# A change to a kernel

A Trainium2 kernel in raw Bass. Each change is traced through the code before it is run; then its result is given, and at the end why.

## The inputs

From the reference program:

~~~python
kernel_name = 'mk_sandwich_d1_jaxref_r8_91a45b'
~~~

The reference program's inputs, by name, type and shape:

~~~text
L0_attn_hidden_states: float32 [4, 512, 512]
L0_attn_q_codes: int32 [512, 4096]
L0_attn_q_scales: float32 [4, 4096]
L0_attn_k_codes: int32 [512, 1024]
L0_attn_k_scales: float32 [4, 1024]
L0_attn_v_codes: int32 [512, 1024]
L0_attn_v_scales: float32 [4, 1024]
L0_attn_o_codes: int32 [4096, 512]
L0_attn_o_scales: float32 [32, 512]
L0_ffn_gate_w: int32 [1376, 512]
L0_ffn_gate_s: float32 [1376]
L0_ffn_up_w: int32 [1376, 512]
L0_ffn_up_s: float32 [1376]
L0_ffn_down_w: int32 [512, 1376]
L0_ffn_down_s: float32 [512]
~~~

## The kernel

This version passes the check below. Parts that the changes do not touch are left out, as marked.

~~~python
from contextlib import ExitStack
import concourse.bass as bass
from concourse import mybir
F32 = mybir.dt.float32
F16 = mybir.dt.float16
I32 = mybir.dt.int32
ALU = mybir.AluOpType
ACT = mybir.ActivationFunctionType
AX = mybir.AxisListType.X
P = 128
NB, S, D = 4, 512, 512
NH, NKV, HD = 32, 8, 128
GS = 128
HG = NH // NKV
KT = D // P
TT = S // P
NT = NB * TT
UNITS = NKV * NB
QW, KW = HG * HD, HD
GW = QW + 2 * KW
DFF = 1376
FT = -(-DFF // P)
FLAST = DFF - (FT - 1) * P
EPS = 1e-5
X_UP = 16.0
W_UP = 1024.0
P_UP = 4096.0
O_UP = 16.0
H_DOWN = 1.0 / 16.0
QK_UP = 16.0
SCORE_SCALE = float(HD) ** -0.5 / (QK_UP * QK_UP)
MASKED = 32768.0
# ... lines 33 to 37 left out
PW = 1280
# ... lines 39 to 41 left out
START = ("K", "V", "Q0", "Q1", "Q2", "Q3")
def sequence(slots):
    return tuple(x for pieces in slots for x in ("O0", "O1", "O2") + pieces + ("O3",))
def made(U, r, h, slots, back=0):
# ... lines 46 to 48 left out
    for piece in slots[h - back]:
        if piece[0] in "KVQ":
            at = names.index(piece)
            upto = [name for name in names[:at + 1] if name[0] in "KVQ"]
            result.append((U + 1, 1 - r, piece, at % 2, pieces_before(U) + len(upto),
                           act_before(U) + sum(map(act_takes, upto))))
    return result
def pieces_before(U):
    return len(START) * (U + 1)
def outs_before(U):
    return 16 * U - 4
def act_takes(piece):
    return 1 if piece == "V" else 2
def act_before(U):
    return 11 * (U + 1)
def rope_index(V, piece):
    return 5 * V + (0 if piece == "K" else 1 + int(piece[1]))
def after(eng, sem, value):
    if isinstance(value, int) and value <= 0:
        return
# ... lines 69 to 75 stand in the diff
        def sem(name):
            return ctx.enter_context(nc.semaphore(name))
        def psum(name, shape):
            return ctx.enter_context(nc.psum_tensor(name, shape, F32))
        def sb(name, shape, dt, where=ctx):
            return where.enter_context(nc.sbuf_tensor(name, shape, dt))
        ps_s = psum("ps_s", [P, 3, 512])
        ps_o = psum("ps_o", [P, 512])
        ps_t = psum("ps_t", [P, 2, 512])
# ... lines 85 to 89 left out
        ffn_w = sb("ffn_w", [P, 2 * KT * DFF + FT * D], F16)
        gate_w = ffn_w[:, 0:KT * DFF].rearrange("p (k f) -> p k f", k=KT)
        up_w = ffn_w[:, KT * DFF:2 * KT * DFF].rearrange("p (k f) -> p k f", k=KT)
        down_w = ffn_w[:, 2 * KT * DFF:].rearrange("p (k d) -> p k d", k=FT)
        xs = ffn_w[:, 0:2 * NT * D].bitcast(F32).rearrange("p (t d) -> p t d", d=D)
        gate_f = sb("gate_f", [P, FT], F32)
        up_f = sb("up_f", [P, FT], F32)
        down_f = sb("down_f", [P, D], F32)
        ident = sb("ident", [P, P], F32)
        stats = sb("stats", [P, 4, 6], F32)
        mv = sb("mv", [P, 4, 2], F32)
        ve = sb("ve", [P, 4], F32)
        rstd = sb("rstd", [P, 4], F32)
# ... lines 103 to 107 left out
        w_hi = sb("w_hi", [P, 2 * KT, GW], F16, att)
        w_lo = sb("w_lo", [P, 2 * KT, GW], F16, att)
        wo = sb("wo", [P, 2 * HG, D], F16, att)
        wo_scale = sb("wo_scale", [P, NH, KT], F32, att)
        w_code = sb("w_code", [P, 2, GW], I32, att)
        w_scale = sb("w_scale", [P, 2, GW], F32, att)
        o_code = sb("o_code", [P, 2, D], I32, att)
        w_val = sb("w_val", [P, GW], F32, att)
# ... lines 116 to 121 left out
        prob = sb("prob", [P, 2, PW], F32, att)
# ... lines 123 to 128 left out
        mask_f = sb("mask_f", [P, P], F32, att)
        big_id = sb("big_id", [P, P], F16, att)
        mask = sb("mask", [P, P], F16, att)
        neg_max = sb("neg_max", [P, 2, TT], F32, att)
        exp_bias = sb("exp_bias", [P, 2, TT], F32, att)
        exp_sum = sb("exp_sum", [P, 2, TT], F32, att)
        inv_sum = sb("inv_sum", [P, 2, TT], F32, att)
        att.close()
        silu = sb("silu", [P, 2, S], F32)
        hid = sb("hid", [P, 2, S], F32)
        h_hi = sb("h_hi", [P, FT, S], F16)
# ... lines 140 to 145 stand in the diff
        o_in = [sem("o_in0"), sem("o_in1")]
        ffn_in = sem("ffn_in")
        sc_in = sem("sc_in")
        res_in = [sem("res_in0"), sem("res_in1")]
        out_dma = [sem(f"out_dma{i}") for i in range(TT)]
        pool_passed = sem("pool_passed")
        sp_passed = sem("sp_passed")
        half_set = sem("half_set")
        y_zero = sem("y_zero")
        sc_cv = sem("sc_cv")
        mask_set = sem("mask_set")
# ... lines 157 to 162 stand in the diff
        xt_lo = sem("xt_lo")
        w_cent = sem("w_cent")
        w_prod = sem("w_prod")
        w_hid = sem("w_hid")
        w_lod = sem("w_lod")
        o_cent = sem("o_cent")
        piece_ps = sem("piece_ps")
        piece_act = sem("piece_act")
# ... lines 171 to 181 left out
        t_ps = sem("t_ps")
# ... lines 183 to 197 left out
        m_xhi = sem("m_xhi")
        m_xlo = sem("m_xlo")
        g_ps = sem("g_ps")
        u_ps = sem("u_ps")
        silu_done = sem("silu_done")
        hid_done = sem("hid_done")
        h_hid = sem("h_hid")
        h_lod = sem("h_lod")
# ... lines 206 to 211 stand in the diff
            def load_x(b):
                sp.dma_start(xs[:, b * TT:(b + 1) * TT, :],
                             x[b].rearrange("(t p) d -> p t d", p=P)).then_inc(x_in[b], 16)
            def load_w(n, buf):
# ... lines 216 to 242 stand in the diff
            for m in range(2):
                load_o(m, m)
            load_w(4, 0)
# ... lines 246 to 256 stand in the diff
                load_o(U + 5, (r + 1) % 2)
            with sp.Fori(0, UNITS // 2 - 1) as p:
                for r in range(2):
                    unit(2 * p + r, r)
            def load_res(t):
                after(sp, m_res, t - 1)
                sp.dma_start(xres[:, t % 2, :], x[t // TT, (t % TT) * P:(t % TT + 1) * P, :]).then_inc(res_in[t % 2], 16)
            sp.wait_ge(rot_sum, 5 * UNITS)
            for t in range(TT):
                load_res(t)
            for c in range(NB):
# ... lines 268 to 270 left out
                for i in range(TT):
                    t = c * TT + i
                    sp.wait_ge(out_rdy, t + 1)
                    sp.dma_start(out[t // TT, (t % TT) * P:(t % TT + 1) * P, :], z[:, i, :]).then_inc(out_dma[i], 16)
            for i in range(TT):
                sp.wait_ge(out_dma[i], 16 * NB)
        @block.gpsimd
        def _(pool):
            pool.memset(minus_half[:, :], -0.5).then_inc(half_set, 1)
            pool.wait_ge(half_set, 1)
# ... lines 281 to 288 stand in the diff
                pool.wait_ge(w_cent, n - KT + 1)
                pool.tensor_tensor(w_val[:, :], w_val[:, :], w_scale[:, buf, :], ALU.mult).then_inc(w_prod, 1)
            def rotate(V, vpar, piece, acted, taken):
                buf = rope_index(vpar, piece) % 2
                pool.wait_ge(piece_act, acted)
                pool.tensor_tensor(swap[:, buf, :], swap[:, buf, :], sin[:, :], ALU.mult).then_inc(sin_done, 1)
                pool.wait_ge(piece_dve, taken)
                pool.wait_ge(sin_done, rope_index(V, piece) + 1)
                pool.tensor_tensor(rot[:, buf, :], rot[:, buf, :], swap[:, buf, :], ALU.add).then_inc(rot_sum, 1)
            def normalise(n, hp):
                pool.wait_ge(inv_done, n + 1)
                pool.sem_inc(pool_passed)
                for group in GROUPS:
                    for i in group:
                        a = P_AT[i]
                        t = prob[:, hp, a:a + (i + 1) * P]
                        pool.tensor_scalar(t, t, inv_sum[:, hp, i:i + 1], P_UP, ALU.mult, ALU.mult).then_inc(norm_done, 1)
# ... lines 306 to 326 stand in the diff
            full = (FT - 1) * P
            pool.dma_start(down_w[:, 0:FT - 1, :], down_t[0:full, :].rearrange("(k p) f -> p k f", p=P)).then_inc(ffn_in, 16)
            pool.dma_start(down_w[0:FLAST, FT - 1, :], down_t[full:DFF, :]).then_inc(ffn_in, 16)
            def power(q):
                pool.wait_ge(m_ve, q + 1)
                pool.tensor_tensor(rstd[:, q % 4:q % 4 + 1], ve[:, q % 4:q % 4 + 1], minus_half[:, 0:1],
                                   ALU.pow).then_inc(m_rstd, 1)
            def unit(U, r, slots, last=False, first=False):
                for h in range(HG):
                    if not (first and h == 0):
# ... lines 337 to 339 left out
                    if not (last and h == HG - 1):
                        normalise(U * HG + h + 1, (h + 1) % 2)
# ... lines 342 to 347 left out
            unit(0, 0, FULL, first=True)
            unit(1, 1, FULL)
            with pool.Fori(1, UNITS // 2 - 1) as p:
                for r in range(2):
                    unit(2 * p + r, r, FULL)
            unit(UNITS - 2, 0, FULL)
            unit(UNITS - 1, 1, LAST, last=True)
            for q in range(2 * TT, 3 * NT):
                power(q)
        @block.scalar
# ... lines 358 to 364 stand in the diff
                act.activation(flat(wo[:, bass.ds(m & (2 * HG - 1), 1), :]), o_code[:, buf, :], ACT.Copy,
                               bias=-8.0).then_inc(o_cent, 1)
            def xt_high(b):
                for t in range(b * TT, (b + 1) * TT):
                    act.wait_ge(xt_ps, t + 1)
                    act.activation(x_hi[:, :, t * P:(t + 1) * P],
                                   ps_t[:, t % 2, :].rearrange("p (k c) -> p k c", k=KT),
                                   ACT.Copy, scale=X_UP).then_inc(xt_hi, 1)
            def rope_high(V, vpar, piece):
                buf = rope_index(vpar, piece) % 2
                if piece == "K":
                    dst = k_hi[:, vpar, :]
                    after(act, s_ps, (V - 1) * HG * NG)
                else:
                    dst = q_hi[:, int(piece[1]), :]
                    after(act, s_ps, ((V - 1) * HG + int(piece[1]) + 1) * NG)
                act.wait_ge(rot_sum, rope_index(V, piece) + 1)
                act.activation(dst, rot[:, buf, :], ACT.Copy).then_inc(rot_hi, 1)
            def take(V, vpar, piece, bank, n):
                act.wait_ge(piece_ps, n + 1)
                if piece == "V":
                    after(act, ot_ps, (V - 1) * HG)
                    act.activation(v_hi[:, vpar, :], ps_p[:, bank, :], ACT.Copy,
                                   scale=1.0 / (X_UP * W_UP)).then_inc(piece_act, 1)
                else:
                    buf = rope_index(vpar, piece) % 2
                    after(act, rot_sum, rope_index(V, piece) - 1)
                    act.activation(swap[0:64, buf, :], ps_p[64:128, bank, :], ACT.Copy).then_inc(piece_act, 1)
                    act.activation(swap[64:128, buf, :], ps_p[0:64, bank, :], ACT.Copy).then_inc(piece_act, 1)
            def start_piece(j):
                take(0, 0, START[j], j % 2, j)
                if j and START[j - 1] != "V":
                    rope_high(0, 0, START[j - 1])
            def exps(n, hp):
                act.wait_ge(bias_done, n + 1)
                after(act, t_ps, (n - 1) * NG)
                for group in GROUPS:
                    for i in group:
                        bank, col = S_AT[i]
                        w = (i + 1) * P
                        act.activation(prob[:, hp, P_AT[i]:P_AT[i] + w], ps_s[:, bank, col:col + w], ACT.Exp,
                                       bias=exp_bias[:, hp, i:i + 1], scale=SCORE_SCALE,
                                       accum_out=exp_sum[:, hp, i:i + 1]).then_inc(exp_done, 1)
            def pt_high(n, g):
                act.wait_ge(t_ps, n * NG + g + 1)
                after(act, ot_ps, n)
                for i in GROUPS[g]:
                    bank, col = T_AT[i]
                    act.activation(pt_hi[:, 0:i + 1, i * P:(i + 1) * P],
                                   ps_t[:, bank, col:col + (i + 1) * P].rearrange("p (j c) -> p j c", j=i + 1),
                                   ACT.Copy).then_inc(pt_hid, 1)
            def ot_high(n, hp):
                act.wait_ge(ot_ps, n + 1)
                after(act, o_ps, (n - 1) * KT)
                act.activation(ot_hi[:, hp, :], ps_o[:, :], ACT.Copy, scale=O_UP / P_UP).then_inc(ot_hid, 1)
            def xn_high(t, bank):
# ... lines 421 to 454 stand in the diff
                    if h == 3 and not last:
                        after(act, o_ps, outs_before(U) + 4)
                        o_centre(U + 4, r % 2)
                    pt_high(n, 0)
                    if h == 2 and not last:
                        act.wait_ge(piece_ps, pieces_before(U))
                        w_high(U + 5)
                    pt_high(n, 1)
                    pt_high(n, 2)
                    if not (first and h == 0):
# ... lines 465 to 467 left out
                    if not (last and h == HG - 1):
                        exps(n + 1, (h + 1) % 2)
                    for V, vpar, piece, bank, taken, acted in made(U, r, h, slots):
                        take(V, vpar, piece, bank, taken - 1)
                    for piece in slots[h]:
                        if piece[0] == "X":
                            xn_high(int(piece[1]), ps_p[:, sequence(slots).index(piece) % 2, :])
                    ot_high(n, h % 2)
            unit(0, 0, FULL, first=True)
            unit(1, 1, FULL)
# ... lines 478 to 487 stand in the diff
                act.wait_ge(hid_done, j + 1)
                after(act, d_ps, c * TT)
                act.activation(h_hi[0:rows, f, :], hid[0:rows, j % 2, :], ACT.Copy).then_inc(h_hid, 1)
            for c in range(NB):
                for f in range(FT):
                    j = c * FT + f
                    rows = P if f < FT - 1 else FLAST
                    if c + 1 < NB and f in (4, 6, 8, 10):
                        xn_high((c + 1) * TT + (f - 4) // 2, ps_t[:, 1, :])
                    act.wait_ge(g_ps, j + 1)
                    after(act, hid_done, j - 1)
                    act.activation(silu[0:rows, j % 2, :], gu_bank[2 * (j % 2)][0:rows, :], ACT.Silu,
                                   scale=gate_f[0:rows, f:f + 1]).then_inc(silu_done, 1)
                    if f:
                        hidden_high(c, f - 1)
                hidden_high(c, FT - 1)
        @block.tensor
        def _(pe):
# ... lines 506 to 512 stand in the diff
                    mm.then_inc(xt_ps, 1)
            def project(V, piece, bank):
                a = QW if piece == "K" else int(piece[1]) * HD
                w0 = ((V >> 2) & 1) * KT
                x0 = (V & (NB - 1)) * S
                for k in range(KT):
                    wh, wl = flat(w_hi[:, bass.ds(w0 + k, 1), a:a + HD]), flat(w_lo[:, bass.ds(w0 + k, 1), a:a + HD])
                    xh, xl = x_hi[:, k, bass.ds(x0, S)], x_lo[:, k, bass.ds(x0, S)]
# ... lines 521 to 524 left out
            def project_v(V, bank):
                w0 = ((V >> 2) & 1) * KT
                x0 = (V & (NB - 1)) * S
                a = QW + KW
                for i in range(TT):
                    o = ps_p[:, bank, i * HD:(i + 1) * HD]
                    for k in range(KT):
                        wh, wl = flat(w_hi[:, bass.ds(w0 + k, 1), a:a + HD]), flat(w_lo[:, bass.ds(w0 + k, 1), a:a + HD])
                        xh, xl = x_hi[:, k, bass.ds(x0 + i * P, P)], x_lo[:, k, bass.ds(x0 + i * P, P)]
# ... lines 534 to 537 left out
            def output(U, h, hp, nt, bank):
                w = flat(wo[:, bass.ds(((U >> 2) & 1) * HG + h, 1), nt * P:(nt + 1) * P])
                pe.matmul(ps_p[:, bank, :], w, ot_hi[:, hp, :], start=True, stop=False)
                pe.matmul(ps_p[:, bank, :], w, ot_lo[:, hp, :], start=False, stop=True).then_inc(o_ps, 1)
            def scores(n, U, upar, h, g):
                if g == 0:
                    pe.wait_ge(rot_lo, rope_index(U, f"Q{h}") + 1)
                    after(pe, exp_done, n * TT)
                for i in GROUPS[g]:
# ... lines 547 to 553 left out
                    mm = pe.matmul(ps_s[:, bank, col + i * P:col + w], big_id[:, :], mask[:, :],
                                   start=False, stop=True)
                mm.then_inc(s_ps, 1)
            def transposes(n, hp, g):
                pe.wait_ge(norm_done, n * TT + DONE[g])
                after(pe, pt_lod, n * TT + DONE[0] if g == 2 else n * TT)
                for i in GROUPS[g]:
                    bank, col = T_AT[i]
                    for j in range(i + 1):
                        mm = pe.transpose(ps_t[:, bank, col + j * P:col + (j + 1) * P],
                                          prob[:, hp, P_AT[i] + j * P:P_AT[i] + (j + 1) * P], ident[:, :])
                mm.then_inc(t_ps, 1)
            def attend(n, U, upar):
                pe.wait_ge(pt_lod, (n + 1) * TT)
                pe.wait_ge(piece_dve, pieces_before(U - 1) + 2)
                after(pe, ot_lod, n)
# ... lines 570 to 576 left out
            def turn_y(t, bank):
                for k in range(KT):
                    mm = pe.transpose(bank[:, k * P:(k + 1) * P],
                                      y[:, t // TT, k, (t % TT) * P:(t % TT + 1) * P], ident[:, :])
                mm.then_inc(y_ps, 1)
            def turn_xn(t, bank):
                pe.wait_ge(m_xn, t + 1)
                for k in range(KT):
                    mm = pe.transpose(bank[:, k * P:(k + 1) * P], xn[:, t % 2, k * P:(k + 1) * P], ident[:, :])
                mm.then_inc(m_xt, 1)
            def start_piece(j):
                after(pe, piece_dve, j - 1)
                if j == 0:
# ... lines 590 to 607 stand in the diff
                def bank_free():
                    if first and idx < 6:
                        return
                    ahead = (sequence(FULL)[-2:] + names)[idx]
                    if idx < 2:
                        outs, pieces = outs_before(U), pieces_before(U)
                    else:
                        outs = outs_before(U) + sum(q[0] == "O" for q in names[:idx - 1])
                        pieces = pieces_before(U) + sum(q[0] in "KVQ" for q in names[:idx - 1])
                    if ahead[0] == "O":
                        after(pe, o_add, outs)
# ... lines 619 to 624 left out
                def out_tile(n, h, nt):
                    nonlocal idx
                    if not (first and h == 0):
# ... lines 628 to 630 left out
                            output(U - 1, HG - 1, 1, nt, idx % 2)
                        else:
                            pe.wait_ge(o_cent, U + 4)
                            output(U, h - 1, (h - 1) % 2, nt, idx % 2)
                    idx += 1
                for h in range(HG):
                    n = U * HG + h
                    more = not (last and h == HG - 1)
# ... lines 639 to 644 stand in the diff
                        scores(*nxt, 1)
                    out_tile(n, h, 0)
                    out_tile(n, h, 1)
                    if more:
                        scores(*nxt, 2)
                    transposes(n, h % 2, 2)
                    out_tile(n, h, 2)
                    for piece in slots[h]:
# ... lines 653 to 658 left out
                        else:
                            pe.wait_ge(w_lod, U + 5)
# ... lines 661 to 664 left out
            unit(0, 0, FULL, first=True)
# ... lines 666 to 679 left out
            for c in range(NB):
                for f in range(FT):
                    j = c * FT + f
                    rows = P if f < FT - 1 else FLAST
# ... lines 684 to 695 left out
                    after(pe, silu_done, j - 1)
                    after(pe, hid_done, j - 1)
                    for w, bank, done in ((gate_w, 2 * (j % 2), g_ps), (up_w, 2 * (j % 2) + 1, u_ps)):
# ... lines 699 to 704 left out
                for i in range(TT):
                    t = c * TT + i
                    after(pe, z_done, t - 1)
                    if t < 2:
                        pe.wait_ge(o_add, outs)
                    for f in range(FT):
                        rows = P if f < FT - 1 else FLAST
                        w = down_w[0:rows, f, :]
                        if i == 0:
                            pe.wait_ge(h_lod, c * FT + f + 1)
                        pe.matmul(ps_p[:, t % 2, :], h_hi[0:rows, f, i * P:(i + 1) * P], w, start=(f == 0), stop=False)
                        mm = pe.matmul(ps_p[:, t % 2, :], h_lo[0:rows, f, i * P:(i + 1) * P], w,
                                       start=False, stop=(f == FT - 1))
                    mm.then_inc(d_ps, 1)
        @block.vector
        def _(dve):
# ... lines 721 to 748 stand in the diff
                    dve.scalar_tensor_tensor(x_lo[:, :, t * P:(t + 1) * P],
                                             ps_t[:, t % 2, :].rearrange("p (k c) -> p k c", k=KT), X_UP,
                                             x_hi[:, :, t * P:(t + 1) * P], ALU.mult, ALU.subtract).then_inc(xt_lo, 1)
            def take(V, vpar, piece, bank, acted):
                dve.wait_ge(piece_act, acted)
                if piece == "V":
                    dve.scalar_tensor_tensor(v_lo[:, vpar, :], ps_p[:, bank, :], 1.0 / (X_UP * W_UP),
                                             v_hi[:, vpar, :], ALU.mult, ALU.subtract).then_inc(piece_dve, 1)
                else:
                    buf = rope_index(vpar, piece) % 2
                    after(dve, rot_lo, rope_index(V, piece) - 1)
                    dve.tensor_tensor(rot[:, buf, :], ps_p[:, bank, :], cos[:, :], ALU.mult).then_inc(piece_dve, 1)
            def rope_low(V, vpar, piece):
                buf = rope_index(vpar, piece) % 2
                hi, lo = (k_hi[:, vpar, :], k_lo[:, vpar, :]) if piece == "K" else \
                    (q_hi[:, int(piece[1]), :], q_lo[:, int(piece[1]), :])
                dve.wait_ge(rot_hi, rope_index(V, piece) + 1)
                dve.tensor_tensor(lo, rot[:, buf, :], hi, ALU.subtract).then_inc(rot_lo, 1)
            def start_piece(j):
                if j == 0:
                    dve.wait_ge(table_in, 64)
                take(0, 0, START[j], j % 2, sum(map(act_takes, START[:j + 1])))
                if j and START[j - 1] != "V":
                    rope_low(0, 0, START[j - 1])
            def add_output(U, h, nt, bank, n):
                dve.wait_ge(o_ps, n + 1)
                tile = flat(y[:, bass.ds(U & (NB - 1), 1), nt, :])
                scale = wo_scale[:, bass.ds(((U >> 2) & (NKV - 1)) * HG + h, 1), nt]
                dve.scalar_tensor_tensor(tile, ps_p[:, bank, :], scale, tile, ALU.mult, ALU.add).then_inc(o_add, 1)
# ... lines 778 to 783 left out
            def bias(n, hp):
                dve.wait_ge(max_done, (n + 1) * TT)
                after(dve, exp_done, (n - 1) * TT)
                dve.tensor_scalar(exp_bias[:, hp, :], neg_max[:, hp, :], SCORE_SCALE, None, ALU.mult).then_inc(bias_done, 1)
# ... lines 788 to 790 left out
            def pt_low(n, g):
                dve.wait_ge(pt_hid, n * TT + DONE[g])
                for i in GROUPS[g]:
                    bank, col = T_AT[i]
                    dve.tensor_tensor(pt_lo[:, 0:i + 1, i * P:(i + 1) * P],
                                      ps_t[:, bank, col:col + (i + 1) * P].rearrange("p (j c) -> p j c", j=i + 1),
                                      pt_hi[:, 0:i + 1, i * P:(i + 1) * P], ALU.subtract).then_inc(pt_lod, 1)
            def ot_low(n, hp):
                dve.wait_ge(ot_hid, n + 1)
# ... lines 800 to 832 stand in the diff
            step, asked = [0], [0]
            def link(ins):
                step[0] += 1
                ins.then_inc(m_step, 1)
                dve.wait_ge(m_step, step[0])
            def statistics(source):
                q = asked[0] % 4
                asked[0] += 1
                link(dve.bn_stats(stats[:, q, :], source))
                link(dve.bn_aggr(mv[:, q, :], stats[:, q, :]))
                dve.tensor_scalar(ve[:, q:q + 1], mv[:, q, 1:2], EPS, None, ALU.add).then_inc(m_ve, 1)
# ... lines 844 to 846 left out
            def into_rows(t, bank):
# ... lines 848 to 850 left out
                dve.tensor_scalar(rows_of(t), bank.rearrange("p (k c) -> p k c", k=KT), mv[:, q, 0:1],
                                  rstd[:, q:q + 1], ALU.subtract, ALU.mult).then_inc(y_read, 1)
# ... lines 853 to 858 left out
            def to_xn(t, q):
                dve.wait_ge(m_rstd, asked[0])
                after(dve, m_xt, t - 1)
                dve.tensor_scalar(xn[:, t % 2, :].rearrange("p (k c) -> p k c", k=KT), rows_of(t), mv[:, q, 0:1],
                                  rstd[:, q:q + 1], ALU.subtract, ALU.mult).then_inc(m_xn, 1)
            def xn_low(t, bank):
                dve.wait_ge(m_xhi, t + 1)
                dve.scalar_tensor_tensor(x_lo[:, :, t * P:(t + 1) * P], bank.rearrange("p (k c) -> p k c", k=KT), X_UP,
                                         x_hi[:, :, t * P:(t + 1) * P], ALU.mult, ALU.subtract).then_inc(m_xlo, 1)
            def unit(U, r, slots, last=False, first=False):
                names = sequence(slots)
                def out_tile(h, nt):
                    at = [i for i, name in enumerate(names) if name == f"O{nt}"][h]
                    before = outs_before(U) + h * KT + nt
                    if h:
                        add_output(U, h - 1, nt, at % 2, before)
                    elif not first:
                        add_output(U - 1, HG - 1, nt, at % 2, before)
                for h in range(HG):
# ... lines 878 to 894 left out
                    if not (first and h == 0):
                        for V, vpar, piece, bank, taken, acted in made(U, r, h, slots, 1):
                            if piece != "V":
                                rope_low(V, vpar, piece)
                    if more:
                        invert(n + 1, hp)
                    if h == 3 and not last:
                        w_low(U + 5)
# ... lines 903 to 916 left out
            unit(0, 0, FULL, first=True)
# ... lines 918 to 921 left out
            unit(UNITS - 2, 0, FULL)
            unit(UNITS - 1, 1, LAST, last=True)
            for nt in range(KT):
                add_output(UNITS - 1, HG - 1, nt, nt % 2, 4 * UNITS * HG - 4 + nt)
            def hidden_low(c, f):
                j = c * FT + f
                rows = P if f < FT - 1 else FLAST
                dve.wait_ge(h_hid, j + 1)
# ... lines 930 to 936 stand in the diff
                link(dve.tensor_scalar(z[:, i, :], z[:, i, :], mv[:, q, 0:1], rstd[:, q:q + 1],
                                       ALU.subtract, ALU.mult))
                zi = z[:, i, :].rearrange("p (k c) -> p k c", k=KT)
                dve.tensor_tensor(zi, zi, rows_of(t), ALU.add).then_inc(out_rdy, 1)
            for c in range(NB):
                for f in range(FT):
                    j = c * FT + f
                    rows = P if f < FT - 1 else FLAST
# ... lines 945 to 948 left out
                    after(dve, h_lod, j - 1)
                    dve.scalar_tensor_tensor(hid[0:rows, j % 2, :], gu_bank[2 * (j % 2) + 1][0:rows, :],
                                             up_f[0:rows, f:f + 1], silu[0:rows, j % 2, :],
                                             ALU.mult, ALU.mult).then_inc(hid_done, 1)
# ... lines 953 to 958 left out
                hidden_low(c, FT - 1)
                for i in range(TT):
                    t = c * TT + i
                    dve.wait_ge(d_ps, t + 1)
                    after(dve, out_dma[i], 16 * c)
                    dve.tensor_tensor(z[:, i, :], ps_p[:, t % 2, :], down_f[:, :], ALU.mult).then_inc(z_done, 1)
                    dve.wait_ge(z_done, t + 1)
                    finish(t, statistics(z[:, i, :]))
def rope_tables():
    import numpy as np
    f32 = np.float32
    inv = f32(1.0) / f32(10000.0) ** (np.arange(0, HD, 2, dtype=f32) / f32(HD))
    angle = np.arange(S, dtype=f32)[:, None] * inv[None, :]
    up = f32(QK_UP / (X_UP * W_UP))
    cos, sin = np.cos(angle).T * up, np.sin(angle).T * up
    return np.concatenate([cos, cos]).astype(f32), np.concatenate([-sin, sin]).astype(f32)
def halves(a):
# ... lines 976 to 981 stand in the diff
    from concourse.bass_utils import run_bass_kernel_spmd
    given = {k.replace("L0_", "").replace("attn_", "").replace("ffn_", ""): np.asarray(v) for k, v in inputs.items()}
# ... lines 984 to 996 stand in the diff
    }
    arrays = {k: np.ascontiguousarray(v) for k, v in arrays.items()}
    nc = bacc.Bacc("TRN2", target_bir_lowering=False, num_devices=1)
    args = [nc.dram_tensor(k, v.shape, mybir.dt.from_np(v.dtype), kind="ExternalInput").ap() for k, v in arrays.items()]
    out = nc.dram_tensor("out", (NB, S, D), F32, kind="ExternalOutput").ap()
    layer(nc, *args, out)
    return run_bass_kernel_spmd(nc, [arrays], core_ids=[0]).results[0]["out"]
~~~

## The check

Each version is built for the chip and then run in the instruction-level simulator with its race detector on. The run must end, and the outputs must be finite and agree with the reference within bounds. A version can fail by a data race, a semaphore race, a deadlock, NaN or inf, wrong values, a read of memory that it has not written, or a refusal by the build. The simulator fills memory that was never written with NaN and refuses most reads of bytes that still belong to an earlier tile.

## Change 1, to the kernel above

~~~diff
--- before.py
+++ after.py
@@ -69,7 +69,7 @@
     eng.wait_ge(sem, value)
 def flat(ap):
     return ap.rearrange("p a w -> p (a w)")
-def layer(nc, x, q_codes, q_scales, k_codes, k_scales, v_codes, v_scales, o_codes, o_scales,
+def layer(nc, x, w_codes, w_scales, o_codes, o_scales,
           gate_t, gate_s, up_t, up_s, down_t, down_s, cos_t, sin_t, ident_in, mask_in, out):
     ctx = ExitStack()
     with ctx:
@@ -140,6 +140,7 @@
         h_lo = sb("h_lo", [P, FT, S], F16)
         z = sb("z", [P, TT, D], F32)
         x_in = [sem(f"x_in{b}") for b in range(NB)]
+        x0_in = [sem(f"x0_in{i}") for i in range(TT)]
         const_in = sem("const_in")
         table_in = sem("table_in")
         w_in = [sem("w_in0"), sem("w_in1")]
@@ -157,6 +158,7 @@
         ln_stat = sem("ln_stat")
         ln_ve = sem("ln_ve")
         ln_rstd = sem("ln_rstd")
+        ln_first = sem("ln_first")
         ln_done = sem("ln_done")
         xt_ps = sem("xt_ps")
         xt_hi = sem("xt_hi")
@@ -206,6 +208,8 @@
         d_ps = sem("d_ps")
         z_done = sem("z_done")
         out_rdy = sem("out_rdy")
+        def w_product(n):
+            return prob[:, n % 2, 0:GW] if isinstance(n, int) and n < KT else w_val[:, :]
         block = ctx.enter_context(nc.Block())
         @block.sync
         def _(sp):
@@ -216,27 +220,27 @@
                 after(sp, w_prod, n - 1)
                 sp.sem_inc(sp_passed)
                 G, k = (n >> 2) & (NKV - 1), n & (KT - 1)
-                for codes, scales, at, width in ((q_codes, q_scales, 0, QW), (k_codes, k_scales, QW, KW),
-                                                 (v_codes, v_scales, QW + KW, KW)):
-                    sp.dma_start(w_code[:, buf, at:at + width],
-                                 codes[bass.ds(k * P, P), bass.ds(G * width, width)]).then_inc(w_in[buf], 16)
-                    sp.dma_start(w_scale[:, buf, at:at + width],
-                                 scales[bass.ds(k, 1), bass.ds(G * width, width)].to_broadcast([P, width])
-                                 ).then_inc(w_in[buf], 16)
+                sp.dma_start(w_code[:, buf, :],
+                             w_codes[bass.ds(G, 1), bass.ds(k * P, P), :].rearrange("a p w -> p (a w)")
+                             ).then_inc(w_in[buf], 16)
+                sp.dma_start(w_scale[:, buf, :],
+                             w_scales[bass.ds(G, 1), bass.ds(k, 1), :].rearrange("a k w -> (a k) w").to_broadcast([P, GW])
+                             ).then_inc(w_in[buf], 16)
             def load_o(m, buf):
                 after(sp, o_cent, m - 1)
                 sp.sem_inc(sp_passed)
                 H = m & (NH - 1)
                 sp.dma_start(o_code[:, buf, :], o_codes[bass.ds(H * P, P), :]).then_inc(o_in[buf], 16)
-            load_x(0)
+            for i in range(TT):
+                sp.dma_start(xs[:, i, :], x[0, i * P:(i + 1) * P, :]).then_inc(x0_in[i], 16)
             load_w(0, 0)
             sp.dma_start(ident[:, :], ident_in).then_inc(const_in, 16)
             load_w(1, 1)
+            load_w(2, 0)
+            load_w(3, 1)
             load_x(1)
             for t, src in ((cos, cos_t), (sin, sin_t), (mask_f, mask_in)):
                 sp.dma_start(t[:, :], src).then_inc(table_in, 16)
-            load_w(2, 0)
-            load_w(3, 1)
             load_x(2)
             load_x(3)
             sp.dma_start(wo_scale[:, :, :], o_scales).then_inc(table_in, 16)
@@ -246,11 +250,8 @@
             load_w(5, 1)
             for m in range(2, 5):
                 load_o(m, m % 2)
-            full = (FT - 1) * P
-            with nc.allow_non_contiguous_dma(reason="one scale of a partition each, 1376 of them"):
-                for t, src in ((gate_f, gate_s), (up_f, up_s)):
-                    sp.dma_start(t[:, 0:FT - 1], src[0:full].rearrange("(k p) -> p k", p=P)).then_inc(sc_in, 16)
-                    sp.dma_start(t[0:FLAST, FT - 1:FT], src[full:DFF].rearrange("(p a) -> p a", a=1)).then_inc(sc_in, 16)
+            for t, src in ((gate_f, gate_s), (up_f, up_s)):
+                sp.dma_start(t[:, :], src).then_inc(sc_in, 16)
             sp.dma_start(down_f[:, :], down_s.rearrange("(a d) -> a d", a=1).to_broadcast([P, D])).then_inc(sc_in, 16)
             def unit(U, r):
                 load_w(U + 6, r % 2)
@@ -281,8 +282,15 @@
             def rstd_batch(b):
                 pool.wait_ge(ln_ve, b + 1)
                 pool.tensor_tensor(rstd[:, :], ve[:, :], minus_half[:, :], ALU.pow).then_inc(ln_rstd, 1)
+            def norm_rows(b):
+                rstd_batch(b)
+                pool.wait_ge(ln_rstd, b + 1)
+                for i in range(TT):
+                    t = b * TT + i
+                    pool.tensor_scalar(xs[:, t, :], xs[:, t, :], mv[:, i, 0:1], rstd[:, i:i + 1],
+                                       ALU.subtract, ALU.mult).then_inc(ln_done, 1)
             def dequant_w(n, buf):
-                pool.wait_ge(w_in[buf], 96 * ((n >> 1) + 1))
+                pool.wait_ge(w_in[buf], 32 * ((n >> 1) + 1))
                 after(pool, w_lod, n)
                 pool.sem_inc(pool_passed)
                 pool.tensor_scalar(w_val[:, :], w_code[:, buf, :], -8.0, 1.0, ALU.add, ALU.mult).then_inc(w_cent, 1)
@@ -306,21 +314,21 @@
             def start_piece(j):
                 if START[j] != "V":
                     rotate(0, 0, START[j], sum(map(act_takes, START[:j + 1])), j + 1)
-            rstd_batch(0)
             for b in range(NB):
                 pool.memset(y[:, b, :, :], 0.0).then_inc(y_zero, 1)
-            rstd_batch(1)
+            rstd_batch(0)
+            norm_rows(1)
             pool.wait_ge(table_in, 64)
             start_piece(0)
             start_piece(1)
-            rstd_batch(2)
+            norm_rows(2)
             start_piece(2)
             start_piece(3)
-            rstd_batch(3)
+            norm_rows(3)
             start_piece(4)
+            normalise(0, 0)
             start_piece(5)
             dequant_w(4, 0)
-            normalise(0, 0)
             pool.wait_ge(xt_lo, NT)
             pool.dma_start(gate_w[:, :, :], gate_t.rearrange("(k p) f -> p k f", p=P)).then_inc(ffn_in, 16)
             pool.dma_start(up_w[:, :, :], up_t.rearrange("(k p) f -> p k f", p=P)).then_inc(ffn_in, 16)
@@ -358,7 +366,7 @@
         def _(act):
             def w_high(n):
                 act.wait_ge(w_prod, n + 1)
-                act.activation(flat(w_hi[:, bass.ds(n & (2 * KT - 1), 1), :]), w_val[:, :], ACT.Copy,
+                act.activation(flat(w_hi[:, bass.ds(n & (2 * KT - 1), 1), :]), w_product(n), ACT.Copy,
                                scale=W_UP).then_inc(w_hid, 1)
             def o_centre(m, buf):
                 act.wait_ge(o_in[buf], 16 * ((m >> 1) + 1))
@@ -421,34 +429,34 @@
                 act.wait_ge(m_xt, t + 1)
                 act.activation(x_hi[:, :, t * P:(t + 1) * P], bank.rearrange("p (k c) -> p k c", k=KT),
                                ACT.Copy, scale=X_UP).then_inc(m_xhi, 1)
+            act.wait_ge(const_in, 16)
+            act.activation(big_id[:, :], ident[:, :], ACT.Copy, scale=MASKED).then_inc(mask_set, 1)
+            w_high(0)
             xt_high(0)
-            for n in range(KT):
+            for n in range(1, KT):
                 w_high(n)
-            xt_high(1)
             start_piece(0)
             start_piece(1)
-            xt_high(2)
+            xt_high(1)
             start_piece(2)
             start_piece(3)
+            xt_high(2)
+            act.wait_ge(table_in, 64)
+            act.activation(mask[:, :], mask_f[:, :], ACT.Copy, scale=-MASKED).then_inc(mask_set, 1)
+            start_piece(4)
+            exps(0, 0)
+            start_piece(5)
             xt_high(3)
-            start_piece(4)
-            start_piece(5)
             rope_high(0, 0, START[-1])
-            act.wait_ge(table_in, 64)
-            act.wait_ge(const_in, 16)
-            act.activation(big_id[:, :], ident[:, :], ACT.Copy, scale=MASKED).then_inc(mask_set, 1)
-            act.activation(mask[:, :], mask_f[:, :], ACT.Copy, scale=-MASKED).then_inc(mask_set, 1)
             act.mul(wo_scale[:, :, :], wo_scale[:, :, :], 1.0 / O_UP).then_inc(sc_cv, 1)
-            exps(0, 0)
             w_high(4)
             for m in range(4):
                 o_centre(m, m % 2)
-            act.wait_ge(sc_in, 80)
-            act.mul(gate_f[:, 0:FT - 1], gate_f[:, 0:FT - 1], 1.0 / X_UP).then_inc(sc_cv, 1)
-            act.mul(gate_f[0:FLAST, FT - 1:FT], gate_f[0:FLAST, FT - 1:FT], 1.0 / X_UP).then_inc(sc_cv, 1)
-            act.mul(up_f[:, 0:FT - 1], up_f[:, 0:FT - 1], H_DOWN / X_UP).then_inc(sc_cv, 1)
-            act.mul(up_f[0:FLAST, FT - 1:FT], up_f[0:FLAST, FT - 1:FT], H_DOWN / X_UP).then_inc(sc_cv, 1)
-            act.mul(down_f[:, :], down_f[:, :], 1.0 / H_DOWN).then_inc(sc_cv, 1)
+            def ffn_scales():
+                act.wait_ge(sc_in, 48)
+                act.mul(gate_f[:, :], gate_f[:, :], 1.0 / X_UP).then_inc(sc_cv, 1)
+                act.mul(up_f[:, :], up_f[:, :], H_DOWN / X_UP).then_inc(sc_cv, 1)
+                act.mul(down_f[:, :], down_f[:, :], 1.0 / H_DOWN).then_inc(sc_cv, 1)
             def unit(U, r, slots, last=False, first=False):
                 for h in range(HG):
                     n = U * HG + h
@@ -478,10 +486,11 @@
             with act.Fori(1, UNITS // 2 - 1) as p:
                 for r in range(2):
                     unit(2 * p + r, r, FULL)
+            ffn_scales()
             unit(UNITS - 2, 0, FULL)
             unit(UNITS - 1, 1, LAST, last=True)
             xn_high(TT - 1, ps_t[:, 1, :])
-            act.wait_ge(sc_cv, 6)
+            act.wait_ge(sc_cv, 4)
             def hidden_high(c, f):
                 j = c * FT + f
                 rows = P if f < FT - 1 else FLAST
@@ -506,7 +515,7 @@
             pe.wait_ge(const_in, 16)
             def xt(b):
                 for t in range(b * TT, (b + 1) * TT):
-                    pe.wait_ge(ln_done, t + 1)
+                    pe.wait_ge(ln_first, t + 1) if b == 0 else pe.wait_ge(ln_done, t - TT + 1)
                     after(pe, xt_lo, t - 1)
                     for k in range(KT):
                         mm = pe.transpose(ps_t[:, t % 2, k * P:(k + 1) * P], xs[:, t, k * P:(k + 1) * P], ident[:, :])
@@ -590,18 +599,18 @@
                     pe.wait_ge(w_lod, KT)
                 (project_v(0, j % 2) if START[j] == "V" else project(0, START[j], j % 2))
             xt(0)
-            xt(1)
             start_piece(0)
             start_piece(1)
-            xt(2)
+            xt(1)
             start_piece(2)
             start_piece(3)
-            xt(3)
+            xt(2)
             start_piece(4)
-            start_piece(5)
             pe.wait_ge(mask_set, 2)
             for g in range(NG):
                 scores(0, 0, 0, 0, g)
+            start_piece(5)
+            xt(3)
             def unit(U, r, slots, last=False, first=False):
                 names = sequence(slots)
                 idx = 0
@@ -639,6 +648,8 @@
                     nxt = (n + 1, U, r, h + 1) if h < HG - 1 else (n + 1, U + 1, (r + 1) % 2, 0)
                     if more:
                         scores(*nxt, 0)
+                    if first and h == 0:
+                        pe.wait_ge(xt_lo, NT)
                     transposes(n, h % 2, 0)
                     transposes(n, h % 2, 1)
                     if more:
@@ -721,28 +732,28 @@
             def w_low(n):
                 dve.wait_ge(w_hid, n + 1)
                 at = bass.ds(n & (2 * KT - 1), 1)
-                dve.scalar_tensor_tensor(flat(w_lo[:, at, :]), w_val[:, :], W_UP, flat(w_hi[:, at, :]),
+                dve.scalar_tensor_tensor(flat(w_lo[:, at, :]), w_product(n), W_UP, flat(w_hi[:, at, :]),
                                          ALU.mult, ALU.subtract).then_inc(w_lod, 1)
             def dequant(n):
-                dve.wait_ge(w_in[n % 2], 96 * (n // 2 + 1))
-                after(dve, w_lod, n)
-                dve.scalar_tensor_tensor(w_val[:, :], w_code[:, n % 2, :], -8.0, w_scale[:, n % 2, :],
+                dve.wait_ge(w_in[n % 2], 32 * (n // 2 + 1))
+                after(dve, w_lod, n - 1)
+                dve.scalar_tensor_tensor(w_product(n), w_code[:, n % 2, :], -8.0, w_scale[:, n % 2, :],
                                          ALU.add, ALU.mult).then_inc(w_prod, 1)
             def norm_stats(b):
-                dve.wait_ge(x_in[b], 16)
                 for i in range(TT):
+                    dve.wait_ge(x_in[b], 16) if b else dve.wait_ge(x0_in[i], 16)
                     dve.bn_stats(stats[:, i, :], xs[:, b * TT + i, :]).then_inc(ln_stat, 1)
                 for i in range(TT):
                     dve.wait_ge(ln_stat, 2 * TT * b + TT)
+                    after(dve, ln_done, (b - 1) * TT)
                     dve.bn_aggr(mv[:, i, :], stats[:, i, :]).then_inc(ln_stat, 1)
                 dve.wait_ge(ln_stat, 2 * TT * (b + 1))
                 dve.tensor_scalar(ve[:, :], mv[:, :, 1], EPS, None, ALU.add).then_inc(ln_ve, 1)
-            def norm_rows(b):
-                dve.wait_ge(ln_rstd, b + 1)
+            def norm_first():
+                dve.wait_ge(ln_rstd, 1)
                 for i in range(TT):
-                    t = b * TT + i
-                    dve.tensor_scalar(xs[:, t, :], xs[:, t, :], mv[:, i, 0:1], rstd[:, i:i + 1],
-                                      ALU.subtract, ALU.mult).then_inc(ln_done, 1)
+                    dve.tensor_scalar(xs[:, i, :], xs[:, i, :], mv[:, i, 0:1], rstd[:, i:i + 1],
+                                      ALU.subtract, ALU.mult).then_inc(ln_first, 1)
             def xt_low(b):
                 for t in range(b * TT, (b + 1) * TT):
                     dve.wait_ge(xt_hi, t + 1)
@@ -800,33 +811,33 @@
                 dve.scalar_tensor_tensor(ot_lo[:, hp, :], ps_o[:, :], O_UP / P_UP, ot_hi[:, hp, :],
                                          ALU.mult, ALU.subtract).then_inc(ot_lod, 1)
             norm_stats(0)
-            norm_rows(0)
             dequant(0)
+            norm_first()
+            dequant(1)
+            w_low(0)
             xt_low(0)
-            w_low(0)
-            for n in range(1, KT):
-                dequant(n)
-                w_low(n)
+            dequant(2)
+            w_low(1)
+            dequant(3)
+            w_low(2)
+            w_low(3)
             norm_stats(1)
-            norm_rows(1)
-            xt_low(1)
             start_piece(0)
             start_piece(1)
+            xt_low(1)
             norm_stats(2)
-            norm_rows(2)
-            xt_low(2)
             start_piece(2)
             start_piece(3)
+            xt_low(2)
             norm_stats(3)
-            norm_rows(3)
-            xt_low(3)
             start_piece(4)
-            start_piece(5)
-            rope_low(0, 0, START[-1])
             for g in range(NG):
                 maxima(0, 0, g)
             bias(0, 0)
+            start_piece(5)
             invert(0, 0)
+            xt_low(3)
+            rope_low(0, 0, START[-1])
             w_low(4)
             dve.wait_ge(y_zero, NB)
             dve.wait_ge(sc_cv, 1)
@@ -930,7 +941,7 @@
                 dve.tensor_tensor(h_lo[0:rows, f, :], hid[0:rows, j % 2, :], h_hi[0:rows, f, :],
                                   ALU.subtract).then_inc(h_lod, 1)
             xn_low(TT - 1, ps_t[:, 1, :])
-            dve.wait_ge(sc_cv, 6)
+            dve.wait_ge(sc_cv, 4)
             def finish(t, q):
                 i = t % TT
                 dve.wait_ge(m_rstd, asked[0])
@@ -976,6 +987,12 @@
     import numpy as np
     r, c = a.shape
     return np.ascontiguousarray(a.reshape(r, c // HD, HD // 2, 2).transpose(0, 1, 3, 2).reshape(r, c))
+def by_group(*arrays):
+    import numpy as np
+    return np.concatenate([a.reshape(a.shape[0], NKV, -1).transpose(1, 0, 2) for a in arrays], axis=2)
+def by_partition(scales):
+    import numpy as np
+    return np.pad(scales, (0, FT * P - DFF)).reshape(FT, P).T
 def kernel(**inputs):
     import numpy as np
     import concourse.bacc as bacc
@@ -984,13 +1001,12 @@
     cos, sin = rope_tables()
     arrays = {
         "x": given["hidden_states"],
-        "q_codes": halves(given["q_codes"]), "q_scales": halves(given["q_scales"]),
-        "k_codes": halves(given["k_codes"]), "k_scales": halves(given["k_scales"]),
-        "v_codes": given["v_codes"], "v_scales": given["v_scales"],
+        "w_codes": by_group(halves(given["q_codes"]), halves(given["k_codes"]), given["v_codes"]),
+        "w_scales": by_group(halves(given["q_scales"]), halves(given["k_scales"]), given["v_scales"]),
         "o_codes": given["o_codes"],
         "o_scales": given["o_scales"].reshape(NH, KT, P).transpose(2, 0, 1),
-        "gate_t": given["gate_w"].T, "gate_s": given["gate_s"],
-        "up_t": given["up_w"].T, "up_s": given["up_s"],
+        "gate_t": given["gate_w"].T, "gate_s": by_partition(given["gate_s"]),
+        "up_t": given["up_w"].T, "up_s": by_partition(given["up_s"]),
         "down_t": given["down_w"].T, "down_s": given["down_s"],
         "cos_t": cos, "sin_t": sin,
         "ident_in": np.eye(P, dtype=np.float32), "mask_in": np.triu(np.ones((P, P), np.float32), 1),
~~~

### Trace

1. Hunks in order.
- `layer` takes `w_codes, w_scales` instead of six arrays.
- New semaphores: four `x0_in`, and `ln_first`.
- New `w_product(n)`: `prob[:, n % 2, 0:GW]` for an int n < 4, else `w_val`.
- SP: two DMAs per `load_w`; x batch 0 arrives in four DMAs; `load_w(2)` and `load_w(3)` move ahead of `load_x(1)`; the gate and up scales take one DMA each.
- Pool: `norm_rows` for batches 1 to 3; the weight wait becomes 32 per load; `normalise(0, 0)` goes before `start_piece(5)`.
- ACT: reordered start; `ffn_scales` moves behind the loop; `sc_cv` total 4.
- PE: reordered start; batch 0 waits `ln_first`; new `xt_lo` wait before the first `transposes`.
- DVE: `dequant` into `w_product`; `norm_first`; reordered start.
- Host: `by_group` and `by_partition`.

2. Host shapes. Q codes (512, 4096) become (8, 512, 512), K and V become (8, 512, 128) each; joined, (8, 512, 768), and GW = 4*128 + 256 = 768. Q, K, V order matches `QW` and `QW + KW`. Scales give (8, 4, 768), indexed G then k. The slice `[1, 128, 768]` rearranged to `p (a w)` is [128, 768]; the kernel's `flat` already merges a size-1 axis beside a partial width. The scale slice is one row broadcast to 128. The `arrays` order equals the signature. `by_partition` pads 1376 by 32 to 1408 = 11*128 and gives (128, 11), the shape of `gate_f`; element k*128+p lands at [p, k]. Closed.

3. DMA counts. Each `load_w` adds 32 to `w_in[buf]`. n = 0, 2, 4 wait for 32, 64, 96, on DVE and then Pool. Could n = 2's increments meet n = 0's wait? `after(sp, w_prod, n - 1)` holds load 2 until product 0 is done, load 3 until product 1, so no. `sc_in` gets three DMAs = 48, waited in full. `table_in` gets 3 + 1 = 64. `sc_cv` is 1 + 3 = 4. Each `x0_in[i]` has one DMA.

4. `prob` as product buffer. Width 768 fits PW = 1280. `dequant(0)` and `dequant(1)` write halves 0 and 1. `dequant(2)` waits `w_lod` >= 1, so `w_low(0)` is finished, and that waited `w_hid` >= 1, so ACT's read is finished too. `dequant(3)` waits 2. `w_high` waits `w_prod`, `w_low` waits `w_hid`. n = 4 falls to `w_val`, which Pool writes; Fori values are no ints and give `w_val`, and n = 5, 6, 35 in the peeled units are >= 4. Can `exps(0, 0)` overwrite half 0 before `w_low(2)` read it? PE's `start_piece(0)` waits `w_lod` >= 4, then scores, maxima, bias and exps follow by semaphore. Closed.

5. Removed cover: earlier, `xt(1)` on PE waited `xt_lo` >= 4 (t = 5) before the first projection. Now `xt(0)` ends at a wait for `xt_lo` >= 2, and `start_piece(0)` waits only `pe.wait_ge(w_lod, KT)`. Who orders x_lo tiles 2 and 3 before the matmuls? On DVE, `xt_low(0)` is issued before `dequant(2)`, `w_low(1)`, `dequant(3)`, `w_low(2)`, `w_low(3)`. `w_lod` = 4 is attached to the last of them. The Trainium skill's PSUM page calls the VectorE queue strict FIFO with engine-attached increments firing on completion, and its VectorE page says the next op, if it is held, waits for the pipe to empty. It also warns that the drain is no visibility fence for a same-engine read with no semaphore; here the reader waits on a completion semaphore several ops later. x_hi is covered since `xt_low` waited `xt_hi` >= 4. This is the thinnest ordering, and it holds provided a later completion stands for the earlier ones.

6. Norm buffers. `norm_first` (DVE) reads `mv` after the `ln_stat` wait and `rstd` after `ln_rstd` >= 1. Could `bn_aggr` for batch 1 overwrite `mv`? Its readers are earlier ops on DVE, and `xt_low(0)` has waited behind `ln_first`, `xt_ps`, `xt_hi`. Batch 2 waits `ln_done` >= 4 and batch 3 waits 8, covering Pool's reads of `mv`. `ve`: batch 1 follows `ln_rstd` >= 1; later ones follow the `ln_done` waits. `rstd`: `rstd_batch(1)` waits `ln_ve` >= 2, which comes after `xt_low(0)`, so `norm_first` has finished reading. Batches 2 and 3 follow `ln_done` 4 and 8 through `ln_ve`. Pool's writes of `xs` follow `ln_ve`, hence `x_in[b]` and `bn_stats`. PE waits t-3: t = 4 gives 1, t = 15 gives 12 = 3*4. Two fp32 pointer scalars over SBUF are legal for Pool, and every core stays in its own partitions.

7. Deadlock, early part. DVE `dequant(0)` needs load 0. `norm_first` needs Pool's `rstd_batch(0)`, behind memsets only. `dequant(1)` needs load 1. SP's load 3 needs `w_prod` 2, then x1 follows. DVE `w_low(0)` needs ACT `w_high(0)`, which is issued before `xt_high(0)`. PE t = 2 needs `xt_lo` 1, after `w_low(0)`: fine. ACT `w_high(2)` needs `dequant(2)`, after `xt_low(0)`, and all of `xt_high(0)` is ahead of it. No cycle.

8. Deadlock, middle. DVE `norm_stats(1)` feeds Pool `norm_rows(1)`, then Pool `start_piece(0)`. DVE `start_piece(1)` does rope_low K, needing ACT's rope_high K and rot_sum 1: available. `xt_low(1)` follows PE `xt(1)` with `ln_done` 4. `norm_stats(2)` waits 4, feeds `norm_rows(2)`; Pool `start_piece(2)` then serves Q0 for DVE `start_piece(3)`. `norm_stats(3)` waits 8, feeds `norm_rows(3)` before Pool's `start_piece(4)`.

9. Deadlock, first head. PE scores wait `rot_lo` >= 2, given by DVE `start_piece(3)`, and `mask_set` 2, given by ACT before `start_piece(4)`. DVE maxima and bias precede its `start_piece(5)`; ACT exps precedes ACT's. DVE `start_piece(5)` takes Q3 and needs rot_hi 4, from Q2, rotated by Pool's `start_piece(4)` before `normalise(0, 0)`. Then `invert` releases Pool, which rotates Q3 for rot_sum 5. ACT reaches rope_high Q3 after `xt_high(3)`, which needs only PE and DVE `xt_low(3)`, placed after `invert`. PE t = 14 waits 13 and gets it. `w_low(4)` needs Pool `dequant_w(4)` after that. No cycle. The call counts of `pool_passed` and `sp_passed` by the start of the units are unchanged.

10. PSUM. `xt(3)` uses both `ps_t` banks; `transposes(0, ...)` would write them, and `pe.wait_ge(xt_lo, NT)` orders that after the last ACT and DVE reads. `start_piece(5)` into `ps_p` bank 1 waits `piece_dve` >= 4, the Q1 take. `scores(1, ...)` waits `exp_done` >= 4.

11. FFN. Pool's weight DMA over `xs` still waits `xt_lo` >= 16, after every transpose. ACT's `ffn_scales` waits on DMAs that SP issues after `load_o(4)` (`o_cent` >= 3, met at the start). DVE and ACT wait `sc_cv` 4 before use. No wait is left on `x_in[0]` in printed lines.

12. Forecast: no failure follows from the printed lines. The riskiest new access is the first projection's read of x_lo tiles 2 and 3, closed by `pe.wait_ge(w_lod, KT)` behind `xt_low(0)` in DVE order; if it failed, it would be as a data race.

Verdict before the run: it passes the check (chance of passing: 82 in 100).

### Result

The version passed the check.

## Why change 1 passed

A near version failed with a data race:

~~~text
PsumBankConflict: PSUM bank conflict (core 0): Activation READ(ps_t) and the earlier PE WRITE(ps_t) both use PSUM bank 4, partitions 0-31, and nothing orders them: the earlier instruction is PE instruction #196 and engine Activation is only synchronized with PE instructions through #184.
Prior Instruction I-2382 :  PE Matmult out=[dt.float32@ps_t_set+384:[[1024, 128], [1, 128]]] in=[dt.float32@ident_set:[[128, 128], [1, 128]], dt.float32@prob_set+384:[[2560, 128], [1, 128]]] start_tensor_calc=True stop_tensor_calc=True is_transpose=True tile_size=(128, 128) tile_position=(0, 0)  update:S[t_ps]++1
[cut]
~~~

From that version to this one:

~~~diff
--- before.py
+++ after.py
@@ -649,4 +649,6 @@
                     if more:
                         scores(*nxt, 0)
+                    if first and h == 0:
+                        pe.wait_ge(xt_lo, NT)
                     transposes(n, h % 2, 0)
                     transposes(n, h % 2, 1)
~~~

The most fragile place is the handover of `ps_t` on PE. The change puts `xt(3)` last before the units and moves `normalise(0, 0)` ahead of Pool's `start_piece(5)`. `exps(0, 0)` also precedes `xt_high(3)` on ACT, so `norm_done` no longer implies that batch 3 has been read.

For head 0, `transposes` waits only on `norm_done`, because its `pt_lod` value for groups 0 and 1 is 0. The loop in `xt(3)` ends at t = 15 with `xt_lo` >= 14, which leaves tiles 14 and 15 possibly unread. `pe.wait_ge(xt_lo, NT)` waits for all 16, and each `xt_low` follows its `xt_high`.

The near version lacks that line. Its message names a PE transpose from `prob` at `ps_t_set+384`, updating `t_ps`, against an Activation read of bank 4. `ps_s` has three banks and `ps_o` one, so bank 4 is the first of `ps_t`. The read is likely tile 14 in `xt_high(3)`; the message does not name the tile.

Before the change, DVE ran `xt_low(3)` before the maxima that lead to `exps(0, 0)`, which protected the same transposes. The deciding rule is in the message and on the PSUM page: two engines on one bank and quadrant must be ordered, because the hardware does not arbitrate.

The trace in hindsight. The forecast was right. Step 10 decided it: it found that `transposes(0, ...)` reuses both banks after `xt(3)` and named the `xt_lo` wait that closes this. Step 12 ranked the x_lo read as riskiest, while the near version failed at the place step 10 closed. The pass settles, for the simulator, the doubt of step 5 about completion order on DVE; it settles nothing about the chip. Step 11 speaks of printed lines only for `x_in[0]`.

To carry over. When a start-up sequence is reordered so that the next user of a PSUM bank no longer depends on the last reader, check whether that user's own waits cover the final tiles, since a two-bank loop's wait on `t - 1` leaves its last two tiles open.
